# A change to a kernel

A Trainium2 kernel in raw Bass. Each change is traced through the code before it is run; then its result is given, and at the end why.

## The inputs

From the reference program:

~~~python
kernel_name = 'mk_hybrid_d2_jaxref_r8_12bae8'
~~~

The reference program's inputs, by name, type and shape:

~~~text
L0_attn_a_x: float32 [2, 512, 512]
L0_attn_a_w_q: float32 [512, 512]
L0_attn_a_w_k: float32 [512, 512]
L0_attn_a_w_v: float32 [512, 512]
L0_attn_a_w_o: float32 [512, 512]
L0_attn_b_W_in: float32 [2048, 512]
L0_attn_b_conv_w: float32 [1024, 4]
L0_attn_b_conv_b: float32 [1024]
L0_attn_b_W_x: float32 [64, 1024]
L0_attn_b_W_dt: float32 [1024, 32]
L0_attn_b_b_dt: float32 [1024]
L0_attn_b_A_log: float32 [1024, 16]
L0_attn_b_D: float32 [1024]
L0_attn_b_W_out: float32 [512, 1024]
L0_ffn_w_gate: float32 [1376, 512]
L0_ffn_b_gate: float32 [1376]
L0_ffn_w_up: float32 [1376, 512]
L0_ffn_b_up: float32 [1376]
L0_ffn_w_down: float32 [512, 1376]
L0_ffn_b_down: float32 [512]
L1_attn_a_wq: float32 [4096, 512]
L1_attn_a_wk: float32 [1024, 512]
L1_attn_a_wv: float32 [1024, 512]
L1_attn_a_wo: float32 [512, 4096]
L1_attn_b_w_gate: float32 [1376, 512]
L1_attn_b_w_up: float32 [1376, 512]
L1_attn_b_w_down: float32 [512, 1376]
L1_ffn_route_w: float32 [8, 512]
L1_ffn_A: float32 [8, 16, 512]
L1_ffn_Bw: float32 [8, 512, 16]
~~~

## The kernel

This version passes the check below. Parts that the changes do not touch are left out, as marked.

~~~python
from contextlib import ExitStack
import numpy as np
import concourse.bass as bass
from concourse import mybir
F32 = mybir.dt.float32
F32R = mybir.dt.float32r
I32 = mybir.dt.int32
BF16 = mybir.dt.bfloat16
ALU = mybir.AluOpType
ACT = mybir.ActivationFunctionType
AX = mybir.AxisListType
P = 128
B, L, H = 2, 512, 512
# ... lines 14 to 16 left out
D_IN, N_ST, R_DT, K_CONV = 1024, 16, 32, 4
DT = D_IN // P
A_HEADS, A_DK = 32, 16
G_KV, G_REP, G_HD = 8, 4, 128
# ... lines 21 to 24 left out
A_QUADS = A_HEADS // 4
A_ROWS = 3 * A_DK
A_LAG = 6
A_SLOTS = 4
A_VW = 32
K_BITS = 31
K_DVE = [1, 2]
ARENA = 19300
TOPK = INTER // 2
TK_W = [512, 512, INTER - 1024]
LN_EPS, RMS_EPS = 1e-5, 1e-6
RING, RING_IN = 8, 4
HL = L // 2
QS = 8
NG = 4
SEG = HL + 1
G_RING, DA_RING = 3, 3
G_KEEP = G_REP + 2
def unit_names():
    names = [(w, m) for m in range(HC) for w in ("aq", "ak")]
    names += [("av", c) for c in range(HC)] + [("ao", c) for c in range(HC)]
    names += [(w, k) for k in range(FK) for w in ("fg", "fu", "fd")]
    names += [(w, i) for i in range(DT) for w in ("mx", "mg", "mo")]
    names += [("gv", i) for i in range(2 * HC)] + [("gk", g) for g in range(G_KV)]
    names += [(w, h) for h in range(G_KV * G_REP) for w in ("gq", "go")]
    names += [(w, j, c) for j in range(len(TK_W)) for w in ("tg", "tu") for c in range(HC)]
    names += [("td", k) for k in range(FK)]
    return names
UNIT_AT = {n: i for i, n in enumerate(unit_names())}
def schedule():
    s = []
    def ffn(b, up=5):
        s = []
        for k in range(FK + 1):
            s += [[("fgate", b, k, up)], [("fproj", b, k, up)], [("fmul", b, k, up)]] if k < FK else []
            s[-3 if k < FK else -1] += [("fdown", b, k - 1)] if k else []
        return s
    def flat(parts):
        return [item for part in parts for item in part]
    def scan(b):
        return [("scan", b, half, i, q) for half in range(2) for i in range(DT) for q in range(N_ST // QS)]
    def back(b):
        return [("mback", b, i) for i in range(DT + 1)]
    def front(b):
        return [("mproj", b), ("mssm", b), ("mturn", b)]
    def mix(a, c):
        out, done = [], 0
        for n, item in enumerate(a):
            out.append(item)
            want = (n + 1) * len(c) // len(a)
# ... lines 75 to 88 stand in the diff
    s += [("ln_rows", 0), ("gqa", 1), ("ln_turn", 0), ("ln_rows", 1), ("gate", 0, 0), ("ln_turn", 1), ("lora_h", 1, 0), ("gate", 0, 1)]
    s += [("lora_t", 1, 0), ("lora_out", 1, 0), ("ln_rows", 1), ("gate", 0, 2), ("ln_turn", 1)] + [("gate", 1, j) for j in range(len(TK_W))]
    s += [("topk", 1), ("ln_rows", 0), ("ln_turn", 0), ("ln_rows", 1), ("lora_h", 0, 1), ("ln_turn", 1), ("lora_t", 0, 1)]
    s += [("lora_h", 1, 2), ("lora_out", 0, 1), ("lora_t", 1, 2), ("lora_out", 1, 2)]
    return s
def gqa_units():
    names = [("gk", 0), ("gq", 0), ("gk", 1), ("gq", 1), ("gq", 2)]
    free = {name: n + 1 for n, name in enumerate(names)}
    for h in range(GH):
        held = h % G_REP == 1 and h > G_REP
        if h + 3 < GH:
            names.append(("gq", h + 3))
            free[names[-1]] = len(names) - (1 + G_REP if held else 0)
        if h % G_REP == 0 and h:
            names += [("go", h - G_REP + r) for r in range(G_REP)]
        if h % G_REP == 3 and h // G_REP + 2 < G_KV:
            names.append(("gk", h // G_REP + 2))
            free[names[-1]] = len(names)
    return names + [("go", GH - G_REP + r) for r in range(G_REP)], free
def item_units(item):
    kind = item[0]
    if kind == "attn_qk":
        return [(w, m) for m in range(HC) for w in ("aq", "ak")]
    if kind == "attn_v":
        return [("av", c) for c in range(HC)]
    if kind == "attn_out":
        return [("ao", c) for c in range(HC)]
    if kind == "fgate":
        return [("fg", item[2])]
    if kind == "fproj":
        return [("fu", item[2])]
    if kind == "fdown":
        return [("fd", item[2])]
    if kind == "mproj":
        return [("mx", i) for i in range(DT)]
    if kind == "mback":
        i = item[2]
        return ([("mg", i)] if i < DT else []) + ([("mo", i - 1)] if i else [])
    if kind == "gqa_v":
        return [("gv", item[2] * HC + k) for k in range(HC)]
    if kind == "gqa":
        return gqa_units()[0]
    if kind == "topk":
        return [("tu", j, c) for j in range(len(TK_W)) for c in range(HC)] + B * [("td", k) for k in range(FK)]
    if kind == "gate":
        return [("tg", item[2], c) for c in range(HC)]
    return []
def counted(of_batch):
    turns = [(b, t) for b in range(B) for t in of_batch(b)]
    def before(n, b, t, back):
        at = n * len(turns) + turns.index((b, t)) - back
        if at < 0:
            return None
        n, (b, t) = at // len(turns), turns[at % len(turns)]
        return b, n * len(of_batch(b)) + of_batch(b).index(t) + 1
# ... lines 144 to 149 stand in the diff
        out[name] = (at, at + w)
        at += w
    return out, at
CONST, CONST_W = columns([("ident", P), ("rev", E), ("mask", P), ("key_scale", P), ("cos", L), ("sin", L)])
SMALL, SMALL_W = columns([("b_gate", FK), ("b_up", FK), ("conv_w", DT * K_CONV), ("conv_b", DT), ("b_dt", DT), ("D", DT),
                          ("A_log", DT * N_ST), ("W_x", DT * 64), ("W_dt", D_IN), ("route_A", HC * (E * R_LORA + E)), ("Bw", H)])
SEMS = """const_in rope_in small_in bdown_in x_in_0 x_in_1 x_in_2 x_in_3 x_other x_out unit_in_0 unit_in_1 unit_in_2 unit_in_3
unit_hi unit_split unit_used consts_ready eps_set negA_exp dve_step act_step x_added
ln_stat ln_sqrt ln_rows ln_turned ln_hi ln_lo
a_proj a_hi a_lo a_stack_out_0 a_stack_out_1 a_stack_in_0 a_stack_in_1 a_stack_in_2 a_stack_in_3 a_v a_v_kept a_ones a_kept_ones
# ... lines 160 to 166 stand in the diff
k_bits k_cand_0 k_cand_1 k_less_0 k_less_1 k_count_0 k_count_1 k_thr k_diff k_mask k_gate k_up k_silu k_up_kept k_abs k_masked k_turned k_hi k_lo k_acc
""".split()
def added_by_row(items):
    per = dict(attn_out=TT, gqa=TT * G_KV, lora_out=TT, topk=B * TT)
    total, done = 0, {}
    for it in items:
        n = per.get(it[0], 0)
        if it[0] == "fdown" and it[2] == FK - 1 or it[0] == "mback" and it[2] == DT:
            n = TT
        total += n
        done[it[1]] = total if n else done.get(it[1], 0)
    return done
def hybrid_layers(nc, x_d, units_d, const_d, small_d, bdown_d, out_d):
    items = schedule()
    order = [u for it in items for u in item_units(it)]
    down_units = [u for u, name in enumerate(order) if name[0] in ("fd", "mo", "td")]
    row_done = added_by_row(items)
    first_unit, n = [], 0
    for it in items:
        first_unit.append(n)
        n += len(item_units(it))
    with ExitStack() as ctx:
        def sb(name, shape, dt=F32):
            return ctx.enter_context(nc.sbuf_tensor(name, shape, dt))
        s = {n: ctx.enter_context(nc.semaphore(n)) for n in SEMS}
        unit_in = [s["unit_in_0"], s["unit_in_1"], s["unit_in_2"], s["unit_in_3"]]
        stack_in = [s["a_stack_in_0"], s["a_stack_in_1"], s["a_stack_in_2"], s["a_stack_in_3"]]
        x_in = [s["x_in_0"], s["x_in_1"], s["x_in_2"], s["x_in_3"]]
        bc_in = [s["m_bc_in_0"], s["m_bc_in_1"]]
        max_in = [s["a_max_in_0"], s["a_max_in_1"]]
        cand, less, count = ([s[f"k_{n}_{b}"] for b in range(B)] for n in ("cand", "less", "count"))
        stack_out = [s["a_stack_out_0"], s["a_stack_out_1"]]
        tables = sb("tables", [P, CONST_W + SMALL_W])
        const, small = tables[:, 0:CONST_W], tables[:, CONST_W:]
        loose = sb("loose", [P, 3 * 512])
        bdown, f_g, f_s = loose[:, 0:H], loose[:, 512:1024], loose[:, 1024:1536]
        ra_hi = sb("ra_hi", [P, HC * EW], F32R)
        ra_lo = sb("ra_lo", [P, HC * EW], F32R)
        negA = sb("negA", [P, DT * N_ST])
        eps = sb("eps", [P, 2])
        x = sb("x_sb", [P, B, TT, H])
        hT_hi = sb("hT_hi", [P, B, HC, L], F32R)
        hT_lo = sb("hT_lo", [P, B, HC, L], F32R)
        w_in = sb("w_in", [P, RING_IN, 512])
        w_hi = sb("w_hi", [P, RING, 512], F32R)
        w_lo = sb("w_lo", [P, RING, 512], F32R)
        stat = sb("stat", [P, TT, 6])
        mv = sb("mv", [P, TT, 2])
        sd = sb("sd", [P, TT])
        f_hi = sb("f_hi", [P, 2, 512], F32R)
# ... lines 217 to 220 left out
        def cut(stage, words, parts=1, dt=F32):
# ... lines 222 to 226 left out
            return t[:, :] if parts == 1 else t[:, :].rearrange("p (a c) -> p a c", a=parts)
# ... lines 228 to 242 left out
        m_bc, m_dg = cut("m", N_ST * HL, N_ST), cut("m", 2 * N_ST * P, 2 * N_ST)
        m_C = cut("m", TT * N_ST, TT)
        m_hT = const[:, CONST["cos"][0]:].rearrange("p (a c) -> p a c", a=2)
        m_e, m_l, m_dt = cut("m_rows", 2 * HL, 2), cut("m_rows", 2 * HL, 2), cut("m_rows", 4 * HL, 4)
        m_dtx = cut("m", 2 * HL, 2)
        m_dA, m_st = cut("m", DA_RING * NG * SEG, DA_RING * NG), cut("m", G_RING * NG * SEG, G_RING * NG)
        m_last = cut("m", DT * N_ST)
# ... lines 250 to 283 left out
        for stage in ("l", "l_end", "l_end"):
            l_h.append(cut(stage, TT * EW, TT))
            l_wh.append(cut(stage, TT * P, TT))
            l_whT.append(cut(stage, L))
            for part in (l_eq, l_rank, l_hot):
                part.append(cut(stage, TT * E, TT))
            for part in (l_max, l_first):
                part.append(cut(stage, TT))
# ... lines 292 to 296 left out
        def across(ap, n):
            return ap.unsqueeze(ap.ndim).broadcast_to(list(ap.shape) + [n])
        ident = col("ident")
        stack_d = nc.dram_tensor("stack_scratch", (B, 2, A_HEADS, 3, A_DK, L), F32, kind="Internal").ap()
        bc_d = nc.dram_tensor("bc_scratch", (B, N_ST, L), F32, kind="Internal").ap()
        def counting(eng, step=None):
            made, seen, uses = {}, {}, {}
            def did(ins, sem=None):
                sem = step if sem is None else sem
                ins.then_inc(sem, 1)
                made[sem.name] = made.get(sem.name, 0) + 1
                eng.wait_ge(sem, made[sem.name])
            def go(ins, sem=None):
                sem = step if sem is None else sem
                ins.then_inc(sem, 1)
                made[sem.name] = made.get(sem.name, 0) + 1
# ... lines 313 to 315 left out
            def need(sem, k=1):
                seen[sem.name] = seen.get(sem.name, 0) + k
                eng.wait_ge(sem, seen[sem.name])
# ... lines 319 to 331 left out
        def _(sp):
# ... lines 333 to 344 left out
            def load_bc(b, half, q):
                for r in (q * QS, q * QS + 4):
                    sp.dma_start(m_bc[:, r:r + 4], bc_d[b, r:r + 4, half * HL:(half + 1) * HL].partition_broadcast(P))\
# ... lines 348 to 362 left out
            for n, it in enumerate(items):
                nxt = first_unit[n] + len(item_units(it))
                b = it[1]
                if it[0] == "attn_qk":
                    load_units(nxt)
                    for m in range(HC):
                        if m == HC - 2:
                            load_units(nxt + HC)
                        for qk in range(2):
                            for part, sem, src in ((0, s["a_hi"], a_hi), (1, s["a_lo"], a_lo)):
                                c["need"](sem)
                                for slot in (((0, 1), (2,)), ((0, 2), (1,)))[qk][part]:
                                    sp.dma_start(stack_d[b, qk, 8 * m:8 * m + 8, slot].rearrange("h r t -> h r t"), src[:, qk].bitcast(F32))\
# ... lines 376 to 385 left out
                elif it[0] == "attn_heads":
                    c["need"](s["a_ones"])
                    for row in (A_ROWS, 64 + A_ROWS):
                        sp.dma_start(a_k[row:row + 2].bitcast(F32), a_quad[0:2].unsqueeze(1).broadcast_to([2, 2 * A_SLOTS, L]))\
# ... lines 390 to 399 left out
                elif it[0] == "mturn":
                    c["need"](s["m_rows_kept"])
                    sp.dma_start(bc_d[b], m_ssmT[R_DT:R_DT + N_ST, :]).then_inc(s["m_bc_out"], 16)
# ... lines 403 to 405 left out
                elif it[0] == "scan" and it[2:] in ((0, DT - 1, 1), (1, 0, 0)):
                    load_units(first_unit[n] + RING_IN)
                    left = it[4] * QS // NG
                    sp.wait_ge(s["m_u"], (2 * b + 1) * DT * N_ST // NG - left)
                    load_bc(b, 1, 1 - it[4])
                    load_units(nxt)
                elif it == ("gqa", 0):
                    sp.wait_ge(s["m_y"], B * 2 * DT * 2 * N_ST // NG)
# ... lines 414 to 423 left out
        def _(pool):
# ... lines 425 to 435 left out
                    c["did"](nc.gpsimd.tensor_scalar(w_hi[:, r], raw, 1.0, 1.0, ALU.mult, ALU.mult), s["unit_hi"])
                    c["did"](nc.gpsimd.tensor_tensor(w_lo[:, r], raw, w_hi[:, r].bitcast(F32), ALU.subtract), s["unit_split"])
                    at["u"] += 1
            for n, it in enumerate(items):
# ... lines 440 to 447 left out
                            c["did"](nc.gpsimd.tensor_tensor(k_s[b][t], k_s[b][t], k_abs[b][t], ALU.mult), s["k_masked"])
                        split_units(downs + (b + 1) * FK)
                elif it[0] == "gqa":
# ... lines 451 to 458 left out
                        c["did"](nc.gpsimd.tensor_tensor(sw, sw, col("sin"), ALU.mult), s["g_rot"])
# ... lines 460 to 465 left out
                            c["did"](nc.gpsimd.tensor_tensor(g_q_lo[:, r], g_qk[:, r], g_q_hi[:, r].bitcast(F32), ALU.subtract), s["g_q_split"])
# ... lines 467 to 471 left out
        def _(pe):
# ... lines 473 to 483 left out
            def mm(out, lhsT, rhs, start, stop, sem=None):
# ... lines 485 to 487 left out
                elif at["owed"]:
# ... lines 489 to 538 left out
            def attn_qk(b):
                for m in range(HC):
                    for qk, w in enumerate(("aq", "ak")):
# ... lines 542 to 547 left out
            def attn_heads(b):
# ... lines 549 to 555 left out
                def scores(k, pair):
# ... lines 557 to 562 left out
                    slot, bank = j % A_SLOTS * 2 + pair, pair * 2
# ... lines 564 to 567 left out
                    for h in range(2):
                        rows_in = slice(64 * h, 64 * h + A_ROWS)
                        mm(ps[:, bank + h], a_q[rows_in, slot, r * P:(r + 1) * P], a_k[rows_in, slot], True, True, s["a_scores"] if h else None)
                def scores_T(k, pair):
# ... lines 572 to 580 left out
                    slot = j % A_SLOTS * 2 + pair
                    for h in range(2):
                        rows_in = slice(64 * h, 64 * h + A_ROWS + 2)
                        mm(claim(4 + h, s["a_exp"]), a_k[rows_in, slot, r * P:(r + 1) * P], a_q[rows_in, slot], True, True, s["a_scores_T"])
# ... lines 585 to 612 left out
            def down(name, k, last, split, acc, kp=P):
                need(split)
                hi, lo = unit(name)
                for t in range(TT):
# ... lines 617 to 619 left out
                    mm3(ps[:, t], f_hi[0:kp, k % 2, w], f_lo[0:kp, k % 2, w], hi[0:kp], lo[0:kp], k == 0, k == last,
                        acc if k == last else None)
# ... lines 622 to 640 left out
            def mturn(b):
                need(s["m_rows"])
                o = claim(7, s["m_rows_kept"])
                for t in range(TT):
                    turn(o[0:R_DT + N_ST, t * P:(t + 1) * P], m_ssm[:, t, 0:R_DT + N_ST], s["m_turned"] if t == TT - 1 else None)
            def scan_first(b):
                need(s["m_rows_kept"])
            def scan(b, half, i, q):
                def time_steps(i):
                    o, tokens = claim(6, s["m_dt_clip"]), (half + i // DT) * HL
                    for r in range(2):
                        mm(o[:, r * HL:(r + 1) * HL], col("W_dt", (i % DT + r) * P, (i % DT + r + 1) * P)[0:R_DT],
                           m_ssmT[0:R_DT, tokens:tokens + HL], True, True, s["m_dt_pre"] if r else None)
                if (half, i, q) == (0, 0, 0):
                    scan_first(b)
                    time_steps(0)
                if q == 0 and i % 2 and (half, i) != (1, DT - 1):
                    time_steps(i + 1)
                def states_turned(n, part):
                    o, slot = claim(6 - part, s["m_hT_kept"]), n % G_RING * NG + 2 * part
                    pe.wait_ge(s["m_h"], n + 1)
                    for r in range(2):
                        for t in range(2):
                            turn(o[:, (2 * r + t) * P:(2 * r + t + 1) * P], m_st[:, slot + r, 1 + t * P:1 + (t + 1) * P], s["m_hT"] if r and t else None)
                def outputs(g, part):
                    n = scan_group(b, half, i, g)
                    if (g, part) == (0, 0):
                        claim(7, s["m_y_kept"])
                    if (i, part) == (0, 0):
                        pe.wait_ge(s["m_diag"], 2 * N_ST * (2 * b + half) + 2 * NG * (g + 1))
                    need(s["m_hT_kept"])
                    for r in range(2):
                        st = g * NG + 2 * part + r
                        for t in range(2):
                            mm(ps[:, 7, t * P:(t + 1) * P], m_hT[:, part, (2 * r + t) * P:(2 * r + t + 1) * P], m_dg[:, t * N_ST + st],
                               (st, t) == (0, 0), (st, t) == (N_ST - 1, 1), s["m_y"] if r and t else None)
                for g in range(q * QS // NG, (q + 1) * QS // NG):
                    n = scan_group(b, half, i, g)
                    states_turned(n, 0)
                    if g:
                        outputs(g - 1, 1)
                    states_turned(n, 1)
                    outputs(g, 0)
                if q == N_ST // QS - 1:
                    outputs(N_ST // NG - 1, 1)
# ... lines 686 to 691 left out
            def gqa_v(b, half):
                for t in range(TT):
                    rows(claim(t, s["g_v_kept"]), [("gv", half * HC + k) for k in range(HC)], hT_hi[:, b], hT_lo[:, b], t, 512, s["g_v"], b)
# ... lines 695 to 807 left out
            def topk(_):
                for j, w in enumerate(TK_W):
# ... lines 810 to 823 left out
            stages = dict(ln_turn=ln_turn, attn_qk=attn_qk, attn_v=attn_v, attn_heads=attn_heads, attn_out=attn_out, fgate=fgate, fproj=fproj, fdown=fdown, mproj=mproj, mssm=mssm, mturn=mturn,
                          scan=scan, mback=mback, gqa_v=gqa_v, gqa=gqa, lora_h=lora_h, lora_t=lora_t, lora_out=lora_out, gate=gate, topk=topk)
            pe.wait_ge(s["const_in"], 16)
            for n, it in enumerate(items):
# ... lines 828 to 830 left out
        def _(act):
            c = counting(act, s["act_step"])
            did, go, need, reuse, own = c["did"], c["go"], c["need"], c["reuse"], c["own"]
            A = nc.scalar.activation
            heads_done = {"g": 0, "swap": 0, "counts": 0}
            def ln_rows(b):
                need(s["ln_stat"])
                did(A(sd[:, :], mv[:, :, 1], ACT.Sqrt, bias=eps[:, 0:1]), s["ln_sqrt"])
            def ln_turn(b):
                for k in range(HC):
                    need(s["ln_turned"])
                    go(A(hT_hi[:, b, k], ps[:, k], ACT.Copy), s["ln_hi"])
            def attn_qk(b):
                for m in range(HC):
                    for qk in range(2):
                        need(s["a_proj"])
                        reuse(f"a_hi{qk}", stack_out[qk], 1, 3 * 16)
                        go(A(a_hi[:, qk], ps[:, 4 + qk], ACT.Copy), s["a_hi"])
            def attn_v(b):
                for t in range(TT):
                    need(s["a_v"])
                    did(A(a_v[:, t].rearrange("p (h d) -> p h d", h=A_HEADS)[:, :, 0:A_DK], ps[:, t].rearrange("p (h d) -> p h d", h=A_HEADS), ACT.Copy),
                        s["a_v_kept"])
            def attn_heads(b):
                if b == 0:
                    act.wait_ge(s["small_in"], 16)
                    go(A(negA[:, :], col("A_log"), ACT.Exp), s["negA_exp"])
                def maxima(k):
                    j, bank = k // TT - 1, 6 + (k // TT - 1) % 2
                    if k % TT == 0 and 0 <= j < A_QUADS:
                        need(s["a_max_turned"])
                        reuse(f"max_in{j % 2}", max_in[j % 2], 1, 2 * 16)
                        go(A(a_max_T[0:32, j % 2], ps[0:32, bank, 0:P], ACT.Copy), s["a_max_rows"])
                for k in range(TT * A_QUADS + A_LAG + 3):
                    kQ = k - A_LAG - 5
                    if kQ >= 0 and kQ % TT == 0:
                        quad = kQ // TT
                        act.wait_ge(s["a_values"], TT * (A_QUADS * b + quad + 1))
                        reuse("a_quad", s["a_quad_turned"])
                        go(A(a_quad, ps[:, 6 + quad % 2], ACT.Copy), s["a_quad_kept"])
                    kT = k - A_LAG
                    for pair in range(2):
                        if 0 <= kT < TT * A_QUADS:
                            if kT > 1 or b:
                                act.wait_ge(s["a_values"], TT * A_QUADS * b + max(kT - 1, 0))
                            for h in range(2):
                                need(s["a_scores_T"])
                                go(A(a_pT[:, kT % 2 * 4 + pair * 2 + h], ps[:, 4 + h], ACT.Exp, scale=A_DK ** -0.5), s["a_exp"])
                        if pair == 0:
                            maxima(k)
            def attn_out(b):
                for k in range(HC):
                    need(s["o_turned"])
                    did(A(a_oT_hi[:, k], ps[:, k], ACT.Copy), s["o_hi"])
            def fproj(b, k, up):
                need(s["f_gate"])
                reuse("f_g", s["f_mul"])
                did(A(f_g[:, :], ps[:, 4], ACT.Silu, bias=col("b_gate", k, k + 1)), s["f_gated"])
            def mproj(b):
                need(s["m_pad_zero"])
                for i in range(DT + 1):
                    if i < DT:
                        need(s["m_proj"])
                        reuse("m_pad", s["m_conv"], 2)
                        did(A(m_pad[:, i % 2, K_CONV - 1:K_CONV - 1 + L], ps[:, 4 + i % 2], ACT.Copy), s["m_pad"])
                    if i:
                        need(s["m_conv"])
                        did(A(m_xs[:, i - 1], m_acc[:, (i - 1) % 2], ACT.Silu), s["m_silu"])
            def mssm(b):
                need(s["m_rms_in"])
                did(A(m_rms, m_rms, ACT.Sqrt, bias=eps[:, 1:2]), s["m_rms_sqrt"])
            def mturn(b):
                need(s["m_turned"])
                did(A(m_ssmT[0:R_DT + N_ST, :], ps[0:R_DT + N_ST, 7], ACT.Copy), s["m_rows_kept"])
            def scan(b, half, i, q):
                def time_steps(i):
                    need(s["m_dt_pre"])
                    reuse("m_e", s["m_dt_sub"])
                    for r in range(2):
                        bias = col("b_dt", i % DT + r, i % DT + r + 1)
                        go(A(m_e[:, r], ps[:, 6, r * HL:(r + 1) * HL], ACT.Abs, bias=bias))
                        go(A(m_dt[:, i % 4 + r], ps[:, 6, r * HL:(r + 1) * HL], ACT.Relu, bias=bias), s["m_dt_clip"] if r else None)
# ... lines 913 to 918 stand in the diff
                        act.wait_ge(s["m_y"], 2 * n + part - 1)
                    go(A(m_hT[:, part], ps[:, 6 - part], ACT.Copy), s["m_hT_kept"])
                def diagonal(g):
                    act.wait_ge(s["m_rows"], b + 1)
                    before = scan_group(b, half, 0, 0) - N_ST // NG + g + 1
                    if before > 0:
                        act.wait_ge(s["m_y"], 2 * before)
                    for st in range(g * NG, (g + 1) * NG):
                        for t in range(2):
                            go(A(m_dg[:, t * N_ST + st], ident, ACT.Copy, scale=m_C[:, 2 * half + t, st:st + 1]), s["m_diag"])
                first = scan_group(b, half, 0, 0)
                if (b, half, i, q) == (0, 0, 0, 0):
                    act.wait_ge(s["consts_ready"], 2)
                if (half, i, q) == (0, 0, 0):
                    time_steps(0)
                def decays(n):
                    at = n - scan_group(b, 0, 0, 0)
                    if at >= 2 * DT * N_ST // NG:
                        return
                    tile, g = at // (N_ST // NG) % DT, at % (N_ST // NG)
                    if g == 0 and tile % 2 == 0:
# ... lines 940 to 945 stand in the diff
                for g in range(q * QS // NG, (q + 1) * QS // NG):
                    n = scan_group(b, half, i, g)
# ... lines 948 to 953 stand in the diff
                        states_kept(n - 2, 0)
                        states_kept(n - 2, 1)
                if (i, q) == (DT - 1, N_ST // QS - 1):
                    for back in (1, 0):
                        for part in range(2):
                            states_kept(n - back, part)
                if q == 0 and i % 2 and (half, i) != (1, DT - 1):
                    time_steps(i + 1)
            def mback(b, i):
                if i < DT:
                    need(s["f_gate"])
                    reuse("f_g", s["f_mul"])
                    did(A(f_g[:, :], ps[:, 4 + i % 2], ACT.Silu), s["f_gated"])
            def gqa_v(b, half):
                for t in range(TT):
                    need(s["g_v"])
                    did(A(g_v[:, t, half * 512:(half + 1) * 512], ps[:, t], ACT.Copy), s["g_v_kept"])
            def gqa(b):
                def swap(bank):
                    need(s["g_cos"])
                    reuse("g_sw", s["g_roped"], 2)
                    sw = g_sw[:, heads_done["swap"] % 2]
                    heads_done["swap"] += 1
                    did(A(sw[0:64, :], ps[64:128, bank], ACT.Copy), s["g_swap"])
                    did(A(sw[64:128, :], ps[0:64, bank], ACT.Copy), s["g_swap"])
                def exp(h, t):
                    bank, at_s = g_bank[t]
                    if t % 2 == 0:
                        need(s["g_shift"])
                    if h or b:
                        act.wait_ge(s["g_turned"], (b * GH + h - 1) * TT + t + 1)
                    go(A(g_p[t], g_s0 if t == 0 else ps[:, bank, at_s:at_s + (t + 1) * P], ACT.Exp, bias=g_sh[:, t:t + 1],
                         scale=G_HD ** -0.5, accum_out=g_sum[:, t:t + 1]), s["g_exp"])
                def norm(t):
                    if t % 2 == 0:
                        need(s["g_inv"])
                    go(A(g_p[t], g_p[t], ACT.Copy, scale=g_inv[:, t:t + 1]), s["g_p"])
                def keep_turned(h, t):
                    act.wait_ge(s["g_turned"], (b * GH + h) * TT + t + 1)
                    if h or b:
                        act.wait_ge(s["g_values"], b * GH + h)
                    go(A(g_pT[:, 0:t + 1, t * P:(t + 1) * P], ps[:, 4 + t % 2, 0:(t + 1) * P].rearrange("p (a c) -> p a c", c=P),
                         ACT.Copy), s["g_pT_act"])
                def keep_values(h):
                    need(s["g_values"])
                    if h >= G_KEEP:
                        act.wait_ge(s["g_out"], TT * (b * G_KV + (h - G_KEEP) // G_REP + 1))
                    elif b:
                        act.wait_ge(s["g_out"], TT * G_KV * b)
                    go(A(g_a_hi[:, h % G_KEEP], ps[:, 6], ACT.Copy), s["g_hi"])
# ... lines 1004 to 1029 left out
            def lora_t(b, n):
                need(s["l_turned"])
                go(A(l_whT[n], ps[:, 6], ACT.Copy), s["l_kept"])
            def gate(b, j):
                w = slice(512 * j, 512 * j + TK_W[j])
                for t in range(TT):
                    need(s["k_gate"])
                    did(A(k_s[b][t][:, w], ps[:, b * TT + t, 0:TK_W[j]], ACT.Silu), s["k_silu"])
                    go(A(k_abs[b][t][:, w], k_s[b][t][:, w], ACT.Abs), s["k_abs"])
            def topk(_):
                own(s["k_abs"], 0)
                before, done = counted(lambda b: range(K_DVE[b], TT)), 0
                for n in range(K_BITS):
                    for b in range(B):
                        act.wait_ge(cand[b], n + 1)
                        for t in range(K_DVE[b], TT):
                            last = before(n, b, t, 2)
                            if last:
                                act.wait_ge(count[last[0]], last[1])
                            A(k_sign[:, done % 2], k_abs[b][t], ACT.Sign, bias=k_cand[:, b].bitcast(F32)[:, t:t + 1], scale=-1.0,
                              accum_out=k_diff[:, b, t:t + 1]).then_inc(count[b], 1)
                            done += 1
                for b in range(B):
                    need(s["k_thr"])
                    for t in range(TT):
                        own(s["k_diff"], 0)
                        go(A(k_spare, k_abs[b][t], ACT.Sign, bias=k_cand[:, b].bitcast(F32)[:, t:t + 1], scale=-1.0,
                             accum_out=k_diff[:, b, t:t + 1]), s["k_diff"])
                for b in range(B):
                    for k in range(FK):
# ... lines 1060 to 1062 left out
                        go(A(f_hi[0:kp, k % 2], ps[0:kp, 4 + k % 2], ACT.Copy), s["k_hi"])
            stages = dict(ln_rows=ln_rows, ln_turn=ln_turn, attn_qk=attn_qk, attn_v=attn_v, attn_heads=attn_heads, attn_out=attn_out, fproj=fproj, mproj=mproj, mssm=mssm, mturn=mturn,
                          scan=scan, mback=mback, gqa_v=gqa_v, gqa=gqa, lora_t=lora_t, gate=gate, topk=topk)
            act.wait_ge(s["eps_set"], 2)
            did(A(sd[:, 0:2], eps[:, :], ACT.Sqrt))
            for n, it in enumerate(items):
# ... lines 1069 to 1073 left out
        def _(dve):
# ... lines 1075 to 1077 left out
            done = {"g": 0, "rows": 0, "low": 0, "swap": 0}
# ... lines 1079 to 1084 left out
            def ln_rows(b):
                first = done["rows"] == 0
                done["rows"] += 1
                if done["rows"] == 2:
# ... lines 1089 to 1171 left out
                split(f_hi[:, k % 2], f_lo[:, k % 2], f_s[:, :], s["f_split"])
            def fdown(b, k):
                if k == FK - 1:
                    add_accumulators(b, s["f_acc"])
            def mproj(b):
                did(V.memset(m_pad[:, :, 0:K_CONV - 1], 0.0), s["m_pad_zero"])
                for i in range(DT):
                    need(s["m_pad"])
                    if i >= 2:
                        dve.wait_ge(s["m_silu"], b * DT + i - 1)
                    acc = m_acc[:, i % 2]
                    w = [col("conv_w", i * K_CONV + j, i * K_CONV + j + 1) for j in range(K_CONV)]
                    did(V.tensor_scalar(acc, m_pad[:, i % 2, 0:L], w[0], col("conv_b", i, i + 1), ALU.mult, ALU.add))
                    for j in range(1, K_CONV):
                        did(V.scalar_tensor_tensor(acc, m_pad[:, i % 2, j:j + L], w[j], acc, ALU.mult, ALU.add),
                            s["m_conv"] if j == K_CONV - 1 else None)
            def mssm(b):
                need(s["m_ssm"])
                did(V.tensor_copy(m_ssm, ps[:, 6, 0:TT * 64].rearrange("p (t f) -> p t f", t=TT)), s["m_ssm_kept"])
                did(V.tensor_tensor(m_sq, m_ssm, m_ssm, ALU.mult))
                parts = ((0, R_DT), (R_DT, R_DT + N_ST), (R_DT + N_ST, R_DT + 2 * N_ST))
                for k, (lo, hi) in enumerate(parts):
                    ms = m_rms[:, k * TT:(k + 1) * TT]
                    did(V.reduce_sum(ms, m_sq[:, :, lo:hi], AX.X))
                    did(V.tensor_scalar(ms, ms, 1.0 / (hi - lo), None, ALU.mult), s["m_rms_in"] if k == 2 else None)
                need(s["m_rms_sqrt"])
                did(V.reciprocal(m_rms, m_rms))
                for k, (lo, hi) in enumerate(parts):
                    did(V.tensor_tensor(m_C if k == 2 else m_ssm[:, :, lo:hi], m_ssm[:, :, lo:hi], across(m_rms[:, k * TT:(k + 1) * TT], hi - lo),
                                        ALU.mult), s["m_rows"] if k == 2 else None)
            def scan(b, half, i, q):
                tokens = slice(half * HL, (half + 1) * HL)
                def time_steps_1(i):
                    need(s["m_dt_exp"])
                    did(V.tensor_scalar(m_v, m_e, 1.0, 1.0, ALU.add, ALU.subtract))
                    did(V.tensor_tensor(m_v, m_v, m_e, ALU.subtract))
                def time_steps_2(i):
                    dt = m_dt[:, i % 4:i % 4 + 2]
                    need(s["m_dt_ln"])
                    did(V.tensor_tensor(m_v, m_l, m_v, ALU.subtract), s["m_dt_sub"])
                    did(V.tensor_tensor(dt, dt, m_v, ALU.add))
                    at = (half + i // DT) * HL
                    did(V.tensor_tensor(m_dtx, dt, m_xs[:, i % DT:i % DT + 2, at:at + HL], ALU.mult), s["m_dtx"])
                def skip():
                    pi, ptokens = held.pop()
                    y = m_xs[:, pi, ptokens]
                    need(s["m_y"], 2 * N_ST // NG)
                    did(V.scalar_tensor_tensor(y, y, col("D", pi, pi + 1), ps[:, 7, 0:HL], ALU.mult, ALU.add), s["m_y_kept"])
                def inputs(half, i, g):
                    n = scan_group(b, half, i, g)
# ... lines 1222 to 1232 stand in the diff
                    at = (half * DT + i) * (N_ST // NG) + g + 1
                    return at // (DT * N_ST // NG), at // (N_ST // NG) % DT, at % (N_ST // NG)
                if (i, q) == (0, 0):
                    if half == 0:
# ... lines 1237 to 1243 stand in the diff
                    slot, dA = n % G_RING * NG, n % DA_RING * NG
                    dve.wait_ge(s["m_u"], n + 1)
                    if q == 1 and i % 2 and (half, i) != (1, DT - 1):
                        if g == QS // NG:
# ... lines 1248 to 1254 stand in the diff
                        .then_inc(s["m_h"], 1)
                    after = following(g)
                    if after[1:] != (0, 0):
# ... lines 1258 to 1267 stand in the diff
                        skip()
            def mback(b, i):
                if i < DT:
                    need(s["f_gated"])
                    did(V.tensor_tensor(f_s[:, :], m_xs[:, i], f_g[:, :], ALU.mult), s["f_mul"])
                    c["f_reuse"]()
                    split(f_hi[:, i % 2], f_lo[:, i % 2], f_s[:, :], s["f_split"])
                else:
                    add_accumulators(b, s["f_acc"])
            def gqa(b):
                dve.wait_ge(s["rope_in"], 32)
                def times_cos(out, bank, sem):
                    need(sem)
                    did(V.tensor_tensor(out, ps[:, bank], col("cos"), ALU.mult), s["g_cos"])
                def rope(out, part):
                    need(s["g_rot"])
                    did(V.tensor_tensor(out, part, g_sw[:, done["swap"] % 2], ALU.add), s["g_roped"])
                    done["swap"] += 1
                def rope_k():
                    rope(g_kk, g_kc)
                def first_keys(g):
                    k0, g = g_kk[:, 0:P], g % 2
                    did(V.tensor_copy(g_k0_hi[:, g], k0))
                    did(V.tensor_tensor(g_k0_lo[:, g], k0, g_k0_hi[:, g].bitcast(F32), ALU.subtract))
                    go(V.tensor_scalar(g_kk[:, 0:SYS], g_kk[:, 0:SYS], 0.5, None, ALU.mult))
                    did(V.tensor_scalar(g_kk[:, SYS:IMG], g_kk[:, SYS:IMG], 1.5, None, ALU.mult))
                def split_keys(g):
                    split(g_k_hi[:, g % 2], g_k_lo[:, g % 2], g_kk, s["g_k_split"])
                def whole_keys(g):
                    rope_k()
                    first_keys(g)
                    split_keys(g)
                def rope_q(h):
                    reuse("g_qk", s["g_q_split"], 2)
                    rope(g_qk[:, h % 2], g_qc)
                    did(V.tensor_copy(g_q_hi[:, h % 2], g_qk[:, h % 2]), s["g_q_high"])
                def top(t, src=None):
                    bank, at_s = g_bank[t]
                    return V.reduce_max(g_max[:, t:t + 1], ps[:, bank, at_s:at_s + (t + 1) * P] if src is None else src, AX.X)
                def hide(t):
                    bank, at_s = g_bank[t]
                    own_keys = ps[:, bank, at_s + t * P:at_s + (t + 1) * P]
                    return V.tensor_tensor(own_keys, own_keys, col("mask"), ALU.add)
                def shifts(t):
                    pair = slice(t, t + 2)
                    did(V.tensor_scalar(g_sh[:, pair], g_max[:, pair], -G_HD ** -0.5, None, ALU.mult), s["g_shift"])
                def norms(t):
                    need(s["g_exp"], 2)
                    go(V.reciprocal(g_inv[:, t:t + 2], g_sum[:, t:t + 2]), s["g_inv"])
# ... lines 1317 to 1389 left out
            def lora_h(b, n):
# ... lines 1391 to 1397 left out
                did(V.tensor_tensor(l_rank[n], l_eq[n], col("rev").unsqueeze(1).broadcast_to([P, TT, E]), ALU.mult))
# ... lines 1399 to 1408 left out
            def topk(_):
                def count_low(b, n):
                    dve.wait_ge(cand[b], n + 1)
                    for t in range(K_DVE[b]):
                        last = before(n, b, t, 2)
                        if last:
                            dve.wait_ge(less[last[0]], last[1])
# ... lines 1416 to 1464 left out
                def low():
                    k = done["low"] % FK
                    done["low"] += 1
# ... lines 1468 to 1497 left out
            stages = dict(ln_rows=ln_rows, ln_turn=ln_turn, attn_qk=attn_qk, attn_heads=attn_heads, attn_out=attn_out, fmul=fmul, fdown=fdown, mproj=mproj, mssm=mssm,
                          scan=scan, mback=mback, gqa=gqa, lora_h=lora_h, lora_out=lora_out, topk=topk)
# ... lines 1500 to 1585 left out
~~~

## The check

Each version is built for the chip and then run in the instruction-level simulator with its race detector on. The run must end, and the outputs must be finite and agree with the reference within bounds. A version can fail by a data race, a semaphore race, a deadlock, NaN or inf, wrong values, a read of memory that it has not written, or a refusal by the build. The simulator fills memory that was never written with NaN and refuses most reads of bytes that still belong to an earlier tile.

## Change 1, to the kernel above

~~~diff
--- before.py
+++ after.py
@@ -75,14 +75,23 @@
             out += flat(c[done:want])
             done = want
         return out
+    def at_ends(scans, parts):
+        out, done, ends = [], 0, 2 * DT
+        for n, item in enumerate(scans):
+            out.append(item)
+            tile, last = divmod(n, N_ST // QS)
+            want = (2 * tile + last + 1) * len(parts) // (2 * ends) if last else done + ((tile + 1) * len(parts) // ends - tile * len(parts) // ends) // 2
+            out += flat(parts[done:want])
+            done = want
+        return out + flat(parts[done:])
     def ln(b):
         return [("ln_rows", b), ("ln_turn", b)]
     s += ln(0) + [("attn_qk", 0), ("ln_rows", 1), ("attn_v", 0), ("ln_turn", 1), ("attn_heads", 0)]
     s += [("attn_qk", 1), ("attn_out", 0), ("ln_rows", 0), ("attn_v", 1), ("ln_turn", 0), ("attn_heads", 1)]
     s += flat(ffn(0)[:3]) + [("attn_out", 1), ("ln_rows", 1), ("fgate", 0, 1, 5), ("fproj", 0, 1, 5), ("fmul", 0, 1, 5), ("ln_turn", 1), ("fdown", 0, 0)]
-    s += flat(ffn(0)[6:]) + flat(ffn(1)[:2]) + ln(0) + flat(ffn(1)[2:3]) + front(0) + mix(scan(0), ffn(1, 4)[3:])
+    s += flat(ffn(0)[6:]) + flat(ffn(1)[:2]) + ln(0) + flat(ffn(1)[2:3]) + front(0) + at_ends(scan(0), ffn(1, 4)[3:])
     s += back(0)[:1] + ln(1) + back(0)[1:]
-    s += front(1) + ln(0) + flat(ffn(0)[:3]) + mix(scan(1), ffn(0, 4)[3:])
+    s += front(1) + ln(0) + flat(ffn(0)[:3]) + at_ends(scan(1), ffn(0, 4)[3:])
     s += back(1)[:1] + ln(0) + back(1)[1:]
     s += [("ln_rows", 1), ("gqa_v", 0, 0), ("ln_turn", 1)] + flat(ffn(1)) + [("ln_rows", 1), ("gqa_v", 0, 1), ("ln_turn", 1)]
     s += [("gqa", 0), ("ln_rows", 0), ("gqa_v", 1, 0), ("ln_turn", 0), ("lora_h", 0, 0), ("gqa_v", 1, 1), ("lora_t", 0, 0), ("lora_out", 0, 0)]
@@ -144,6 +153,12 @@
     return before
 def scan_group(b, half, i, g):
     return ((2 * b + half) * DT + i) * (N_ST // NG) + g
+def decays_made(n):
+    per = DT * N_ST // NG
+    return NG * (n + 1) + n // (2 * per) * per + max(n % (2 * per) + 1 - per, 0)
+def lasts_kept(n):
+    per = DT * N_ST // NG
+    return n // (2 * per) * per + min(n % (2 * per) + 1, per)
 def columns(widths):
     at, out = 0, {}
     for name, w in widths:
@@ -160,7 +175,7 @@
 a_scores a_max a_max_split a_max_turned a_max_rows a_max_in_0 a_max_in_1 a_ones_in a_scores_T a_exp a_values a_quad_kept a_quad_turned a_normed o_turned o_hi o_lo a_out
 f_gate f_up f_gated f_mul f_split f_acc
 m_proj m_pad_zero m_pad m_conv m_silu m_ssm m_ssm_kept m_rms_in m_rms_sqrt m_rows m_turned m_rows_kept m_bc_out m_bc_in_0 m_bc_in_1
-m_dt_pre m_dt_exp m_dt_ln m_dt_clip m_dt_sub m_dtx m_dA m_u m_h m_diag m_hT m_hT_kept m_y m_y_kept
+m_dt_pre m_dt_exp m_dt_ln m_dt_clip m_dt_sub m_dtx m_last_kept m_st_zero m_dA m_u m_h m_diag m_hT m_hT_kept m_y m_y_kept
 g_v g_v_kept g_k g_q g_swap g_cos g_rot g_roped g_q_high g_k_split g_q_split g_scores g_shift g_exp g_inv g_p g_turned g_pT_act g_pT_dve
 g_values g_hi g_lo g_out
 l_h l_read l_wh l_turned l_kept l_out
@@ -913,6 +928,12 @@
                     own(s["act_step"], 0)
                     did(A(m_e, m_e, ACT.Exp, scale=-1.0), s["m_dt_exp"])
                     did(A(m_l, m_e, ACT.Ln, bias=1.0), s["m_dt_ln"])
+                def last_kept(n):
+                    at = n - scan_group(b, 0, 0, 0)
+                    if 0 <= at < DT * N_ST // NG:
+                        slot, st = n % G_RING * NG, at * NG
+                        act.wait_ge(s["m_h"], n + 1)
+                        go(A(m_last[:, st:st + NG].unsqueeze(2), m_st[:, slot:slot + NG, HL:SEG], ACT.Copy), s["m_last_kept"])
                 def states_kept(n, part):
                     need(s["m_hT"])
                     if n:
@@ -940,6 +961,12 @@
                         need(s["m_dtx"])
                     if n >= DA_RING:
                         act.wait_ge(s["m_h"], n - DA_RING + 1)
+                    if at >= DT * N_ST // NG:
+                        slot, st = n % G_RING * NG, tile * N_ST + g * NG
+                        act.wait_ge(s["m_last_kept"], lasts_kept(n))
+                        go(A(m_st[:, slot:slot + NG, 0:1], m_last[:, st:st + NG].unsqueeze(2), ACT.Copy), s["m_dA"])
+                    elif g == 0 and tile == 0:
+                        need(s["m_st_zero"])
                     for r in range(NG):
                         st = tile * N_ST + g * NG + r
                         go(A(m_dA[:, n % DA_RING * NG + r, 1:SEG], m_dt[:, tile % 4], ACT.Exp, scale=negA[:, st:st + 1]), s["m_dA"])
@@ -948,6 +975,7 @@
                     if n == scan_group(b, 0, 0, 0):
                         decays(n)
                     decays(n + 1)
+                    last_kept(n - 2)
                     if i == 0:
                         diagonal(g)
                     if n - 2 >= first:
@@ -1222,11 +1250,9 @@
                     slot = n % G_RING * NG
                     if n >= G_RING:
                         dve.wait_ge(s["m_hT"], 2 * (n - G_RING + 1))
+                        dve.wait_ge(s["m_last_kept"], lasts_kept(n - G_RING))
                     if i == 0:
                         dve.wait_ge(bc_in[g * NG // QS], 16 * 2 * (2 * b + half + 1))
-                    if half:
-                        at = i * N_ST + g * NG
-                        go(V.tensor_copy(m_st[:, slot:slot + NG, 0:1], m_last[:, at:at + NG].unsqueeze(2)))
                     go(V.tensor_tensor(m_st[:, slot:slot + NG, 1:SEG], m_dtx[:, i % 2].unsqueeze(1).broadcast_to([P, NG, HL]),
                                        m_bc[:, g * NG:(g + 1) * NG], ALU.mult), s["m_u"])
                 def following(g):
@@ -1237,7 +1263,7 @@
                         time_steps_1(0)
                         time_steps_2(0)
                         go(V.memset(m_dA[:, :, 0:1], 0.0))
-                        did(V.memset(m_st[:, :, 0:1], 0.0))
+                        did(V.memset(m_st[:, :, 0:1], 0.0), s["m_st_zero"])
                     inputs(half, 0, 0)
                 for g in range(q * QS // NG, (q + 1) * QS // NG):
                     n = scan_group(b, half, i, g)
@@ -1248,7 +1274,7 @@
                             time_steps_1(i + 1)
                         else:
                             time_steps_2(i + 1)
-                    dve.wait_ge(s["m_dA"], NG * (n + 1))
+                    dve.wait_ge(s["m_dA"], decays_made(n))
                     own(s["dve_step"], 0)
                     states = m_st[:, slot:slot + NG].rearrange("p a t -> p (a t)")
                     V.tensor_tensor_scan(states, m_dA[:, dA:dA + NG].rearrange("p a t -> p (a t)"), states, 0.0, ALU.mult, ALU.add)\
@@ -1258,10 +1284,6 @@
                         inputs(*after)
                     if held:
                         skip()
-                    if half == 0:
-                        dve.wait_ge(s["m_h"], n + 1)
-                        at = i * N_ST + g * NG
-                        did(V.tensor_copy(m_last[:, at:at + NG].unsqueeze(2), m_st[:, slot:slot + NG, HL:SEG]))
                 if q == N_ST // QS - 1:
                     held.append((i, tokens))
                     if (half, i) == (1, DT - 1):
~~~

### Trace

1. The diff, hunk by hunk.
   - Hunk 1: `at_ends` replaces `mix` for `scan(0)`/`ffn(1, 4)[3:]` and `scan(1)`/`ffn(0, 4)[3:]`. Only item order changes.
   - Hunk 2: adds `decays_made(n)` and `lasts_kept(n)`, both semaphore counts.
   - Hunk 3: adds semaphores `m_last_kept` and `m_st_zero`.
   - Hunk 4: ACT gains `last_kept(n)`, a copy from `m_st[..., HL:SEG]` to `m_last`.
   - Hunk 5: ACT `decays` gains, for the second half, a wait on `m_last_kept` and a copy from `m_last` to `m_st[..., 0:1]`; for the first group of a batch it gains `need(s["m_st_zero"])`.
   - Hunk 6: ACT calls `last_kept(n - 2)` after `decays(n + 1)`.
   - Hunk 7: DVE `inputs` gains a wait on `m_last_kept` and loses its seed copy into column 0.
   - Hunk 8: the DVE memset of column 0 increments `m_st_zero`.
   - Hunk 9: the DVE scan waits for `decays_made(n)`.
   - Hunk 10: DVE loses its wait on `m_h` and its copy into `m_last`.

2. Constants. DT = 8, N_ST = 16, NG = 4, QS = 8, so a tile has 4 groups, an item has 2 groups, and a half has per = 8 * 16 // 4 = 32 groups. Batch 0 has groups 0..63, with half 1 starting at 32. G_RING = DA_RING = 3.

3. `at_ends`: are all parts placed once, in order? `scan(b)` has 32 items, and `divmod(n, 2)` gives tile 0..15. On a tile's second item, `want` is (2*tile + 2) * len // 32 = (tile + 1) * len // 16. On its first item, `want` is `done` plus half of that tile's share. At n = 31 `want` is len, so the trailing `parts[done:]` is empty. Order is kept and nothing is dropped or doubled. All engines and `order` read the same `items`, so unit numbering follows.
   Can the sync queue stall earlier than it did? At `(0, DT - 1, 1)` it loads up to `first_unit[n] + RING_IN`, then waits for `m_u` >= 32 - 2 = 30. The input of group 29 is issued during item (0, 7, 0), by `inputs(*after)` behind scan 28, which needs no unit of a later item. That closes. The body of `load_units` is left out.

4. `decays_made`: does it match the `m_dA` increments? Each group adds four exponentials, and groups with `at >= 32` add one copy.
   - n = 0: 4.
   - n = 31: 128.
   - n = 32: 132 + 0 + max(33 - 32, 0) = 133, which is 128 + 5.
   - n = 63: 256 + 32 = 288.
   - n = 64: 260 + 32 + 0 = 292.
   
   All agree. The increments come from ACT alone, whose queue the Trainium skill's PSUM page calls strict FIFO. The count closes.

5. `m_st_zero`: is it raised once per need? The memset runs in `(i, q) == (0, 0)` with `half == 0`, once per batch. The `need` runs only when `at < 32` with `g == 0 and tile == 0`, so only at = 0, once per batch. On DVE the memset follows `time_steps_2(0)`, which ACT's `time_steps(0)` feeds before `decays(n)`. ACT's `need(s["m_dtx"])` is met before the memset too. No cycle there.
   The preceding `go(V.memset(m_dA[:, :, 0:1], 0.0))` still counts in `dve_step`, and `own(s["dve_step"], 0)` stands before the scan. The body of `own` is left out.

6. Operands of the new ACT copies. Both are SBUF to SBUF, fp32, [P, 4, 1] on each side, with Copy as the function. They are legal for ScalarE.

7. `last_kept` reading `m_st`: is it ordered both ways? The read follows `act.wait_ge(s["m_h"], n + 1)`, so scan n is done. The next writer of column 256 in that slot is `inputs` for n + 3. Its wait is `lasts_kept(n - G_RING)`: for group 3, `lasts_kept(0)` = 1, raised by `last_kept(0)` in ACT's trip n = 2. That trip first does `decays(3)`, which waits for `m_h` >= 1. DVE reaches `inputs` for 3 after scan 2. Trip 2's `last_kept(0)` needs only scan 0, so there is no cycle in the first half.
   The removed DVE wait on `m_h` served the removed copy out of the scan's result; what remains in the trip writes other slots.

8. Column 0 in the second half: can the copy for n collide with scan n - 3 in the same slot? `act.wait_ge(s["m_h"], n - DA_RING + 1)` gives `m_h` >= n - 2, so scan n - 3 is done. The transposes read `1 + t * P` onwards, never column 0. `inputs` writes `1:SEG`. Scan n waits through `decays_made(n)`. No race.

9. The new wait in `decays`: can ACT reach the count it asks for? ACT's trip for group n runs, in this order:
   `decays(n + 1)`
   `last_kept(n - 2)`
   `last_kept` is the only code that raises `m_last_kept`, and this is the only call to it, since the closing `for back in (1, 0)` loop calls only `states_kept`.
   - Trips 0 and 1: n - 2 is -2 and -1, so `0 <= at` fails and nothing is raised.
   - Trip 2: `last_kept(0)`, total 1.
   - Trip 16: `last_kept(14)`, total 15.
   - Trip 30: `decays(31)` has at = 31 and takes no new wait; then `last_kept(28)`, total 29.
   - Trip 31: `decays(32)` comes first, with at = 32.

   In `decays(32)`, `if at >= DT * N_ST // NG:` is 32 >= 32, true. `lasts_kept(32)` is 32 // 64 * 32 + min(32 % 64 + 1, 32) = 0 + 32 = 32. ACT therefore executes `act.wait_ge(s["m_last_kept"], 32)`.

10. Can anything else raise the count from 29 to 32? The missing increments are `last_kept(29)`, `last_kept(30)` and `last_kept(31)`. They are issued in ACT's trips 31, 32 and 33, all behind this wait on ACT's own instruction stream. Could `decays(32)` be skipped? The early return is `at >= 2 * DT * N_ST // NG` = 64, which does not hold. Could the trip differ because of item boundaries? Trip 31 is g = 3 of item (0, 7, 1), and the code in the trip is the same for every item. The wait cannot be met.
    The wait asks for every last column of the first half, while the copy reads only `m_last[:, 0:4]`, group 0's, kept long before.

11. What the other engines do. DVE scan 31 can run, because `decays(31)` was issued in trip 30 and `decays_made(31)` = 128. `inputs` for group 32 then waits for `lasts_kept(29)` = 30 against 29, so DVE stops as well; without that, scan 32 would wait for 133 on `m_dA`. PE stops for ACT's `m_hT_kept`. The stall spreads everywhere.

12. Weighing. Steps 4 to 8 leave no earlier race or unwritten read in groups 0 to 31, and the new order in step 3 shows no earlier stall. The self-wait of steps 9 and 10 depends on no timing: it is met at the end of the first half of batch 0's scan on every schedule. The forecast is a hang, with ACT waiting for 32 on `m_last_kept` while only 29 increments precede the wait.

Verdict before the run: it deadlocks (chance of passing: 2 in 100).

### Result

The version deadlocked.

~~~text
DeadlockException: Deadlock detected!
simulate(): machine quiescent with 30 timeline(s) still parked — deadlock:
  core 0 I-1839: parked on SemWait { wait: SyncWait { sync_type: semaphore, id: 116, ant_name: Some("unit_used"), wait_mode: sem_ge_imm, wait_value: Some(90), wait_reg: None }, receive_overhead_ns: 35 }
  core 0 I-20311: parked on SemWait { wait: SyncWait { sync_type: semaphore, id: 187, ant_name: Some("m_last_kept"), wait_mode: sem_ge_imm, wait_value: Some(32), wait_reg: None }, receive_overhead_ns: 8 }
  core 0 I-26306: parked on SemWait { wait: SyncWait { sync_type: semaphore, id: 161, ant_name: Some("f_up"), wait_mode: sem_ge_imm, wait_value: Some(17), wait_reg: None }, receive_overhead_ns: 7 }
[cut]
~~~

## Trying a fix

Steps 9 and 10 found this fault: I-20311, parked on `m_last_kept` for 32, is ACT's wait in `decays(32)`, behind only 29 increments. The copy needs only the group one half earlier, so the repair must count through `n - DT * N_ST // NG`, giving 1 here.

~~~diff
--- before.py
+++ after.py
@@ -964,5 +964,5 @@
                     if at >= DT * N_ST // NG:
                         slot, st = n % G_RING * NG, tile * N_ST + g * NG
-                        act.wait_ge(s["m_last_kept"], lasts_kept(n))
+                        act.wait_ge(s["m_last_kept"], lasts_kept(n - DT * N_ST // NG))
                         go(A(m_st[:, slot:slot + NG, 0:1], m_last[:, st:st + NG].unsqueeze(2), ACT.Copy), s["m_dA"])
                     elif g == 0 and tile == 0:
~~~

The new counts run from 1 at group 32 to 32 at group 63, and from 33 to 64 in batch 1; each counted increment is issued at least 29 trips earlier, and the read of `m_last` stays ordered. DVE's count of 30 for group 32 is reached in trip 31, after `decays(32)`. The remaining risk is the new item order or arena sharing in left-out lines, which the deadlock could have hidden. A pass is likely. Chance of passing: 88 in 100.

The patched version passed the check.

The run confirms that the patched version ends with accepted outputs in the simulator; it was not run on a chip. The patch cures the fault: the wait counts exactly through the group whose columns the copy reads, so it adds no order beyond that need and gives up no part of the change. The arena sharing that the forecast left open rests on left-out lines; this run met no fault there.

## Why change 1 failed

The deciding rule is from the code: an engine cannot pass a wait whose missing increments all follow it in its own stream. Before the change no such wait stood here: DVE made both copies in its own program order, and `did` made it wait for each copy into `m_last`. A chip would hang as well (not run); the Trainium skill's page on hangs lists unsatisfiable semaphore waits as a usual cause.

The trace in hindsight. The forecast was right, and by the real cause, which steps 9 and 10 established. The message confirms the count asked for; the count reached comes from the code alone. Step 11's DVE figure recounts, but its place for the DVE stop is likely false. `if after[1:] != (0, 0):` skips `inputs` for group 32 behind scan 31, so it is called only at the head of item (1, 0, 0), and `at_ends` can put feed-forward items before that item. The park on `f_up` is likely DVE's in such an `fmul`, waiting for PE; the body of `fmul` is left out. PE's stop is not named in the printed part of the message.

The bodies of `load_units` (step 3) and `own` (step 5) were left out, and the verdict did not rest on them. The patched version, which keeps the new item order and the `decays_made` and `m_st_zero` counts, settles those doubts for the simulator. No second fault showed.

To carry over. When a copy moves to another engine and gains a counted wait there, compute the wait value at the first trip that takes it and, where that same engine alone raises the semaphore, count the increments that it issues before the wait. Check also that the count names the group whose data is read, not the latest group.
